# A change to a kernel

A Trainium2 kernel in Tile for eight cores. Each change is traced through the code before it is run; then its result is given, and at the end why.

## The inputs

From the reference program:

~~~python
kernel_name = 'mk_xattn_ffn_d1_seqx_r2_eda8ad'
~~~

The reference program's inputs, by name, type and shape, before any split over the cores:

~~~text
x: bfloat16 [2, 2048, 512]
ctx_1024: bfloat16 [2, 77, 512]
L0_xattn_Wq: bfloat16 [512, 512]
L0_xattn_Wk: bfloat16 [512, 512]
L0_xattn_Wv: bfloat16 [512, 512]
L0_xattn_Wp: bfloat16 [512, 512]
L0_xattn_bp: bfloat16 [512]
L0_xattn_lq1: bfloat16 [16]
L0_xattn_lk1: bfloat16 [16]
L0_xattn_lq2: bfloat16 [16]
L0_xattn_lk2: bfloat16 [16]
L0_xattn_subln_w: bfloat16 [32]
L0_ffn_gate_w: bfloat16 [8, 512]
L0_ffn_w_gate: bfloat16 [8, 2048, 512]
L0_ffn_w_up: bfloat16 [8, 2048, 512]
L0_ffn_w_down: bfloat16 [8, 512, 2048]
~~~

## The kernel

This version passes the check below.

~~~python
import math
import concourse.bass as bass
from concourse import mybir
from concourse.kernels.custom_comms.mesh import (
    tile_mesh_allgather_device,
    tile_mesh_alltoall_device,
    tile_mesh_reducescatter_device,
)
F32 = mybir.dt.float32
BF = mybir.dt.bfloat16
I32 = mybir.dt.int32
I16 = mybir.dt.int16
ALU = mybir.AluOpType
ACTF = mybir.ActivationFunctionType
AX = mybir.AxisListType
GROUPS = [list(range(8))]
LAM_INIT = 0.8 - 0.6 * math.exp(-0.3 * 4)
EPS = 1e-5
C8 = ("core_a", "core_b", "hbm")
def input_shard_spec():
    return {
        "x": (None, C8, None),
        "L0_ffn_w_gate": (C8, None, None),
        "L0_ffn_w_up": (C8, None, None),
        "L0_ffn_w_down": (C8, None, None),
    }
def kernel(tc, ins, outs):
    nc = tc.nc
    out = outs[0]
    with (
        tc.sbuf_pool(name="const", bufs=1) as cp,
        tc.sbuf_pool(name="work", bufs=2) as wp,
        tc.sbuf_pool(name="one", bufs=1) as op,
        tc.psum_pool(name="psum", bufs=3) as pp,
    ):
        Kernel(tc, nc, ins, out, cp, wp, op, pp).run()
class Kernel:
    def __init__(self, tc, nc, ins, out, cp, wp, op, pp):
        self.tc, self.nc, self.ins, self.out = tc, nc, ins, out
        self.cp, self.wp, self.op, self.pp = cp, wp, op, pp
    def big(self, dt=F32, n=1024, name="big"):
        return self.pp.tile([128, n], dt, tag="big", bufs=2, name=name)
    def sm(self, n=512, dt=F32, name="sm"):
        return self.pp.tile([128, n], dt, tag="sm", bufs=2, name=name)
    def rt(self, n=512, dt=F32, name="rt"):
        return self.pp.tile([128, n], dt, tag="rt", bufs=2, name=name)
    def run(self):
        self.nc.scalar.preload_act_table_set("natural_log_exp_and_others")
        self.idx, self.gt, self.xint, self.xnt, self.pt, self.rows, self.vaug = {}, {}, {}, {}, {}, {}, {}
        self.x2 = [[None, None], [None, None]]
        self.xn2 = [None, None]
        self.afft = [None, None]
        self.load()
        self.consts()
        self.ctx_t()
        self.att_q(0)
        self.keys(0)
        self.att_s(0)
        self.prep()
        self.att_o(0)
        self.exchange(0)
        self.consts_route()
        self.route(0)
        self.gather(0)
        self.att_q(1)
        self.keys(1)
        self.att_s(1)
        self.att_o(1)
        self.exchange(1)
        self.route(1)
        self.gather(1)
        self.ffn(0)
        self.ffn(1)
    def load(self):
        nc, cp, ins = self.nc, self.cp, self.ins
        self.xs = [cp.tile([128, 2, 512], BF, name=f"x{b}") for b in range(2)]
        self.ctx = cp.tile([77, 2, 512], BF, name="ctx")
        wall = self.op.tile([128, 4, 4, 512], BF, name="wall", tag="b16", bufs=3)
        self.wt = {n: wall[:, i, :, :] for i, n in enumerate(["Wq", "Wk", "Wv", "Wp"])}
        def ldx(b):
            nc.sync.dma_start(out=self.xs[b][:], in_=ins["x"][b, :, :].rearrange("(p j) d -> p j d", j=2))
        def ldw(n):
            nc.sync.dma_start_transpose(out=self.wt[n], in_=ins["L0_xattn_" + n][:, :])
        nc.scalar.dma_start(out=self.ctx[:], in_=ins["ctx_1024"].rearrange("b k d -> k b d"))
        self.gw = cp.tile([8, 512], BF, name="gw")
        nc.scalar.dma_start(out=self.gw[:], in_=ins["L0_ffn_gate_w"][:, :])
        ldx(0)
        ldw("Wk")
        ldw("Wq")
        ldw("Wv")
        ldx(1)
        self.bp = cp.tile([1, 512], BF, name="bp")
        nc.sync.dma_start(out=self.bp[:], in_=ins["L0_xattn_bp"][:].unsqueeze(0))
        self.lv = cp.tile([1, 4, 16], BF, name="lv")
        for i, n in enumerate(["lq1", "lk1", "lq2", "lk2"]):
            nc.sync.dma_start(out=self.lv[:, i, :], in_=ins["L0_xattn_" + n][:].unsqueeze(0))
        self.sub = cp.tile([1, 32], BF, name="sub")
        nc.sync.dma_start(out=self.sub[:], in_=ins["L0_xattn_subln_w"][:].unsqueeze(0))
        ldw("Wp")
        self.wg = cp.tile([128, 4, 2048], BF, name="wg")
        self.wu = cp.tile([128, 4, 2048], BF, name="wu")
        self.wd = cp.tile([128, 16, 512], BF, name="wd")
        nc.sync.dma_start_transpose(out=self.wg[:], in_=ins["L0_ffn_w_gate"][0, :, :])
        nc.sync.dma_start_transpose(out=self.wu[:], in_=ins["L0_ffn_w_up"][0, :, :])
        nc.sync.dma_start_transpose(out=self.wd[:], in_=ins["L0_ffn_w_down"][0, :, :])
        self.agd = [nc.dram_tensor(f"agd{b}", [1024, 1024], BF) for b in range(2)]
        self.dense = [[nc.dram_tensor(f"dense{b}{h}", [2048, 256], BF) for h in range(2)] for b in range(2)]
        self.zero = cp.tile([128, 512], BF, name="zero")
        nc.gpsimd.memset(self.zero[:], 0.0)
        for b in range(2):
            for h in range(2):
                nc.sync.dma_start(out=self.dense[b][h][:, :].rearrange("(p f) d -> p (f d)", p=128).rearrange("p (g e) -> p g e", e=512),
                                  in_=self.zero[:].unsqueeze(1).broadcast_to([128, 8, 512]))
    def consts(self):
        nc, cp = self.nc, self.cp
        idf = cp.tile([128, 128], BF, name="idf")
        nc.gpsimd.memset(idf[:], 0.0)
        nc.gpsimd.affine_select(out=idf[:], in_=idf[:], compare_op=ALU.not_equal, fill=1.0,
                                base=0, pattern=[[-1, 128]], channel_multiplier=1)
        self.ident = idf
        self.maskk = cp.tile([96, 6], BF, name="maskk")
        nc.gpsimd.memset(self.maskk[:], 1.0)
        nc.gpsimd.affine_select(out=self.maskk[:], in_=self.maskk[:], compare_op=ALU.is_ge, fill=0.0,
                                base=0, pattern=[[-16, 6]], channel_multiplier=1)
        nc.gpsimd.affine_select(out=self.maskk[:], in_=self.maskk[:], compare_op=ALU.is_ge, fill=0.0,
                                base=15, pattern=[[16, 6]], channel_multiplier=-1)
        self.kaug = []
        for b in range(2):
            k = cp.tile([128, 6, 6, 77], BF, name=f"kaug{b}")
            nc.scalar.activation(out=k[96:128, :, :, :].rearrange("p c h k -> p (c h) k")[:, 0:32, :],
                                 in_=idf[96:128, 96:128].unsqueeze(2).broadcast_to([32, 32, 77]),
                                 func=ACTF.Copy, scale=-1.0)
            self.kaug.append(k)
        self.qaug = []
        for b in range(2):
            q = cp.tile([128, 6, 256], BF, name=f"qaug{b}")
            eng = nc.gpsimd
            eng.memset(q[0:96, 5, :], 0.0)
            eng.memset(self.kaug[b][0:96, 5, 0:2, :], 0.0)
            self.qaug.append(q)
        self.ones = cp.tile([128, 128], BF, name="ones")
        nc.gpsimd.memset(self.ones[:], 1.0)
    def consts_route(self):
        nc, cp = self.nc, self.cp
        self.ones1 = cp.tile([128, 128], BF, name="ones1")
        nc.gpsimd.memset(self.ones1[:], 1.0)
        nc.gpsimd.memset(self.ones1[0:1, :], 0.0)
        self.tri = cp.tile([128, 128], BF, name="tri")
        nc.gpsimd.memset(self.tri[:], 1.0)
        nc.gpsimd.affine_select(out=self.tri[:], in_=self.tri[:], compare_op=ALU.is_ge, fill=0.0,
                                base=0, pattern=[[1, 128]], channel_multiplier=-1)
        self.iotap = cp.tile([128, 1], F32, name="iotap")
        nc.gpsimd.iota(self.iotap[:], pattern=[[0, 1]], base=0, channel_multiplier=1,
                       allow_small_or_imprecise_dtypes=True)
        self.iota1 = cp.tile([128, 128], BF, name="iota1")
        nc.gpsimd.iota(self.iota1[:], pattern=[[1, 128]], base=1, channel_multiplier=0,
                       allow_small_or_imprecise_dtypes=True)
        self.k128 = cp.tile([128, 5], F32, name="k128")
        nc.gpsimd.iota(self.k128[:], pattern=[[128, 5]], base=0, channel_multiplier=0,
                       allow_small_or_imprecise_dtypes=True)
        self.lin1 = cp.tile([128, 1], F32, name="lin1")
        nc.gpsimd.tensor_scalar(out=self.lin1[:], in0=self.iotap[:], scalar1=1.0 / 128, scalar2=1.0, op0=ALU.mult, op1=ALU.add)
        self.thr0 = cp.tile([128, 1], I32, name="thr0")
        nc.gpsimd.iota(self.thr0[:], pattern=[[0, 1]], base=127 << 23, channel_multiplier=-(1 << 23))
        w0 = cp.tile([128, 1], I32, name="w0")
        nc.gpsimd.iota(w0[:], pattern=[[0, 1]], base=126 << 23, channel_multiplier=-(1 << 23))
        w0b = cp.tile([128, 1], I32, name="w0b")
        nc.gpsimd.tensor_scalar(out=w0b[:], in0=w0[:], scalar1=0.0, scalar2=None, op0=ALU.max)
        self.wpow = cp.tile([128, 128], BF, name="wpow")
        nc.gpsimd.tensor_scalar(out=self.wpow[:], in0=self.ones[:], scalar1=w0b[:].bitcast(F32), scalar2=None, op0=ALU.mult)
        self.v5 = []
        for b in range(2):
            v = cp.tile([128, 16, 5], BF, name=f"v5{b}")
            nc.gpsimd.iota(v[:, :, 0], pattern=[[128, 16]], base=0, channel_multiplier=0,
                           allow_small_or_imprecise_dtypes=True)
            nc.gpsimd.iota(v[:, :, 1], pattern=[[0, 16]], base=0, channel_multiplier=1,
                           allow_small_or_imprecise_dtypes=True)
            self.v5.append(v)
    def prep(self):
        nc, cp = self.nc, self.cp
        lp = cp.tile([1, 2, 16], F32, name="lp")
        for i in range(2):
            nc.vector.tensor_tensor(out=lp[:, i, :], in0=self.lv[:, 2 * i, :], in1=self.lv[:, 2 * i + 1, :], op=ALU.mult)
        ls = cp.tile([1, 2], F32, name="ls")
        nc.vector.tensor_reduce(out=ls[:], in_=lp[:], axis=AX.X, op=ALU.add)
        nc.scalar.activation(out=ls[:], in_=ls[:], func=ACTF.Exp)
        nl = cp.tile([1, 1], F32, name="nl")
        nc.vector.tensor_tensor(out=nl[:], in0=ls[:, 1:2], in1=ls[:, 0:1], op=ALU.subtract)
        nc.vector.tensor_scalar(out=nl[:], in0=nl[:], scalar1=-LAM_INIT, scalar2=None, op0=ALU.add)
        onesf = cp.tile([1, 128], F32, name="onesf")
        nc.vector.memset(onesf[:], 1.0)
        ps = self.sm()
        nc.tensor.matmul(ps[:, 0:1], lhsT=onesf[:], rhs=nl[:], start=True, stop=True)
        self.neglam = cp.tile([128, 1], F32, name="neglam")
        nc.vector.tensor_copy(out=self.neglam[:], in_=ps[:, 0:1])
        subr = cp.tile([1, 4, 32], F32, name="subr")
        nc.vector.tensor_scalar(out=subr[:], in0=self.sub[:].unsqueeze(1).broadcast_to([1, 4, 32]),
                                scalar1=1.0 - LAM_INIT, scalar2=None, op0=ALU.mult)
        ps = self.sm()
        nc.tensor.matmul(ps[:, 0:1], lhsT=subr[:].rearrange("a b c -> a (b c)"), rhs=onesf[:, 0:1], start=True, stop=True)
        self.subs = cp.tile([128, 1], F32, name="subs")
        nc.vector.tensor_copy(out=self.subs[:], in_=ps[:, 0:1])
        ps = self.sm(dt=BF)
        for d in range(4):
            nc.tensor.transpose(ps[:, d * 8:(d + 1) * 8], self.gw[:, d * 128:(d + 1) * 128], self.ident[0:8, 0:8])
        self.gwt = cp.tile([128, 4, 8], BF, name="gwt")
        nc.vector.tensor_copy(out=self.gwt[:].rearrange("p a b -> p (a b)"), in_=ps[:, 0:32])
    def ctx_t(self):
        nc, cp = self.nc, self.cp
        ctxt = self.ctxt = cp.tile([128, 4, 2, 77], BF, name="ctxt")
        for b in range(2):
            ps = self.sm(dt=BF)
            for d in range(4):
                nc.tensor.transpose(ps[:, d * 80:d * 80 + 77], self.ctx[:, b, d * 128:(d + 1) * 128],
                                    self.ident[0:77, 0:77])
            nc.scalar.copy(out=ctxt[:, :, b, :], in_=ps[:, 0:320].rearrange("p (d k) -> p d k", d=4)[:, :, 0:77])
    def keys(self, b):
        nc = self.nc
        for c in range(6):
            nh = 6 if c < 5 else 2
            rows = nh * 16
            ps = self.sm()
            for d in range(4):
                nc.tensor.matmul(ps[0:rows, 0:77], lhsT=self.wt["Wk"][:, d, c * 96:c * 96 + rows],
                                 rhs=self.ctxt[:, d, b, :], start=d == 0, stop=d == 3)
            src = ps
            eng = nc.vector
            if b == 1 or c == 4:
                src = self.wp.tile([96, 77], BF, name="ks")
                nc.scalar.copy(out=src[0:rows, :], in_=ps[0:rows, 0:77])
                eng = nc.gpsimd
            eng.tensor_tensor(
                out=self.kaug[b][0:rows, c, 0:nh, :],
                in0=src[0:rows, 0:77].unsqueeze(1).broadcast_to([rows, nh, 77]),
                in1=self.maskk[0:rows, 0:nh].unsqueeze(2).broadcast_to([rows, nh, 77]), op=ALU.mult)
    def values(self, b):
        nc = self.nc
        v = self.cp.tile([77, 16, 33], BF, name=f"vaug{b}")
        ps = self.sm()
        for d in range(4):
            nc.tensor.matmul(ps[0:77, :], lhsT=self.ctxt[:, d, b, :], rhs=self.wt["Wv"][:, d, :], start=d == 0, stop=d == 3)
        nc.scalar.copy(out=v[:, :, 0:32], in_=ps[0:77, :].rearrange("p (h d) -> p h d", d=32))
        nc.gpsimd.memset(v[:, :, 32:33], 1.0)
        self.vaug[b] = v
    def layernorm(self, src, dst, name):
        nc, wp = self.nc, self.wp
        st = wp.tile([128, 6], F32, name=name + "st")
        nc.vector.bn_stats(out=st[:], in_=src)
        mv = wp.tile([128, 2], F32, name=name + "mv")
        nc.vector.bn_aggr(out=mv[:], in_=st[:])
        rs = wp.tile([128, 1], F32, name=name + "rs")
        nc.vector.tensor_scalar(out=rs[:], in0=mv[:, 1:2], scalar1=EPS, scalar2=None, op0=ALU.add)
        nc.scalar.activation(out=rs[:], in_=rs[:], func=ACTF.Ln)
        nc.scalar.activation(out=rs[:], in_=rs[:], func=ACTF.Exp, scale=-0.5)
        nc.vector.tensor_scalar(out=dst, in0=src, scalar1=mv[:, 0:1], scalar2=rs[:, 0:1],
                                op0=ALU.subtract, op1=ALU.mult)
    def transpose4(self, src, dst, scale=None, ps=None, act=False):
        nc = self.nc
        if ps is None:
            ps = self.sm(dt=BF)
        for d in range(4):
            nc.tensor.transpose(ps[:, d * 128:(d + 1) * 128], src[:, d * 128:(d + 1) * 128], self.ident[:])
        v = ps[:].rearrange("p (d t) -> p d t", d=4)
        if act:
            nc.scalar.activation(out=dst, in_=v, func=ACTF.Copy, scale=1.0 if scale is None else scale)
        elif scale is None:
            nc.vector.tensor_copy(out=dst, in_=v)
        else:
            nc.vector.tensor_scalar(out=dst, in0=v, scalar1=scale, scalar2=None, op0=ALU.mult)
    def att_q(self, b):
        nc, wp = self.nc, self.wp
        x = self.xs[b]
        xnt = wp.tile([128, 4, 256], BF, name="xnt")
        for j in range(2):
            xn = wp.tile([128, 512], BF, name="xn")
            self.layernorm(x[:, j, :], xn[:], "ln1")
            self.transpose4(xn, xnt[:, :, j * 128:(j + 1) * 128])
        self.xnt[b] = xnt
    def att_s(self, b):
        nc, wp = self.nc, self.wp
        qa, ka, xnt = self.qaug[b], self.kaug[b], self.xnt[b]
        for c in range(6):
            rows = 96 if c < 5 else 32
            ps = self.sm()
            for d in range(4):
                nc.tensor.matmul(ps[0:rows, 0:256], lhsT=self.wt["Wq"][:, d, c * 96:c * 96 + rows],
                                 rhs=xnt[:, d, :], start=d == 0, stop=d == 3)
            nc.scalar.activation(out=qa[0:rows, c, :], in_=ps[0:rows, 0:256], func=ACTF.Copy, scale=0.25)
        for j in range(2):
            mx = wp.tile([128, 32], BF, name="mx")
            for g in range(3):
                ps = self.big()
                for i in range(2):
                    c = 2 * g + i
                    n = 462 if c < 5 else 154
                    nc.tensor.matmul(ps[:, i * 512:i * 512 + n], lhsT=qa[0:96, c, j * 128:(j + 1) * 128],
                                     rhs=ka[0:96, c, :, :].rearrange("p h k -> p (h k)")[:, 0:n], start=True, stop=True)
                if g < 2:
                    nc.vector.tensor_reduce(
                        out=mx[:, g * 12:(g + 1) * 12].rearrange("p (a h) -> p a h", a=2),
                        in_=ps[:].rearrange("p (a f) -> p a f", a=2)[:, :, 0:462].rearrange("p a (h k) -> p a h k", h=6),
                        axis=AX.X, op=ALU.max)
                else:
                    nc.vector.tensor_reduce(out=mx[:, 24:30], in_=ps[:, 0:462].rearrange("p (h k) -> p h k", h=6),
                                            axis=AX.X, op=ALU.max)
                    nc.vector.tensor_reduce(out=mx[:, 30:32], in_=ps[:, 512:512 + 154].rearrange("p (h k) -> p h k", h=2),
                                            axis=AX.X, op=ALU.max)
            if j == 0:
                self.values(b)
            pm = self.sm(dt=BF)
            nc.tensor.transpose(pm[96:128, 0:128], mx[:], self.ident[:])
            nc.scalar.copy(out=qa[96:128, :, j * 128:(j + 1) * 128],
                           in_=pm[96:128, 0:128].unsqueeze(1).broadcast_to([32, 6, 128]))
        pt = self.op.tile([77, 32, 256], BF, name="pt", tag="b16", bufs=3)
        for g in range(8):
            ps = self.big()
            for i in range(4):
                h = 4 * g + i
                c, hh = h // 6, h % 6
                nc.tensor.matmul(ps[0:77, i * 256:(i + 1) * 256], lhsT=ka[:, c, hh, :], rhs=qa[:, c, :],
                                 start=True, stop=True, skip_group_check=True)
            nc.scalar.activation(out=pt[:, 4 * g:4 * g + 4, :].rearrange("p a f -> p (a f)"), in_=ps[0:77, :], func=ACTF.Exp)
        self.pt[b] = pt
    def att_o(self, b):
        nc, wp, cp = self.nc, self.wp, self.cp
        x, pt = self.xs[b], self.pt[b]
        xn2 = cp.tile([128, 2, 512], BF, name=f"xn2_{b}")
        self.xn2[b] = xn2
        xn2t = wp.tile([128, 4, 256], BF, name="xn2t")
        atts = []
        for j in range(2):
            att = wp.tile([128, 512], BF, name="att")
            atts.append(att)
            for half in range(2):
                ps = self.big()
                pv = ps[:].rearrange("p (k f) -> p k f", k=2)[:, :, 0:264].rearrange("p k (h a d) -> p k h a d", h=4, a=2)
                for kk in range(2):
                    for hh in range(4):
                        hv = half * 8 + kk * 4 + hh
                        for a in range(2):
                            o = kk * 512 + (hh * 2 + a) * 33
                            nc.tensor.matmul(ps[:, o:o + 33], lhsT=pt[:, a * 16 + hv, j * 128:(j + 1) * 128],
                                             rhs=self.vaug[b][:, hv, :], start=True, stop=True, skip_group_check=True)
                s1 = pv[:, :, :, 0, 32]
                s2 = pv[:, :, :, 1, 32]
                r2 = wp.tile([128, 2, 4], F32, name="r2")
                nc.vector.reciprocal(out=r2[:], in_=s2)
                cc = wp.tile([128, 2, 4], F32, name="cc")
                nc.vector.scalar_tensor_tensor(out=cc[:], in0=s1, scalar=self.neglam[:, 0:1], in1=r2[:],
                                               op0=ALU.mult, op1=ALU.mult)
                u = wp.tile([128, 2, 4, 32], F32, name="u")
                nc.vector.tensor_tensor(out=u[:], in0=pv[:, :, :, 1, 0:32],
                                        in1=cc[:].unsqueeze(3).broadcast_to([128, 2, 4, 32]), op=ALU.mult)
                nc.vector.tensor_tensor(out=u[:], in0=u[:], in1=pv[:, :, :, 0, 0:32], op=ALU.add)
                sq = wp.tile([128, 8, 32], F32, name="sq", bufs=1)
                uf = u[:].rearrange("p k h d -> p (k h) d")
                nc.scalar.activation(out=sq[:], in_=uf, func=ACTF.Square)
                ms = wp.tile([128, 8], F32, name="ms")
                nc.vector.tensor_reduce(out=ms[:], in_=sq[:], axis=AX.X, op=ALU.add)
                e1 = wp.tile([128, 2, 4], F32, name="e1")
                nc.scalar.activation(out=e1[:], in_=s1, func=ACTF.Square, scale=math.sqrt(EPS))
                nc.vector.scalar_tensor_tensor(out=ms[:], in0=ms[:], scalar=1.0 / 32, in1=e1[:].rearrange("p k h -> p (k h)"),
                                               op0=ALU.mult, op1=ALU.add)
                nc.scalar.activation(out=ms[:], in_=ms[:], func=ACTF.Ln)
                nc.scalar.activation(out=ms[:], in_=ms[:], func=ACTF.Exp, scale=-0.5)
                nc.vector.tensor_tensor(out=att[:, half * 256:(half + 1) * 256].rearrange("p (h d) -> p h d", d=32),
                                        in0=uf, in1=ms[:].unsqueeze(2).broadcast_to([128, 8, 32]), op=ALU.mult)
        for j in range(2):
            attt = wp.tile([128, 4, 128], BF, name="attt")
            self.transpose4(atts[j], attt[:], scale=self.subs[:, 0:1], act=True)
            py = self.sm()
            for d in range(4):
                nc.tensor.matmul(py[:], lhsT=attt[:, d, :], rhs=self.wt["Wp"][:, d, :], start=d == 0, stop=False)
            nc.tensor.matmul(py[:], lhsT=self.ones[0:1, :], rhs=self.bp[:], start=False, stop=True)
            x2 = cp.tile([128, 512], F32, name=f"x2_{b}_{j}")
            nc.vector.tensor_tensor(out=x2[:], in0=py[:], in1=x[:, j, :], op=ALU.add)
            self.x2[b][j] = x2
        for j in range(2):
            self.layernorm(self.x2[b][j][:], xn2[:, j, :], "ln2")
            self.transpose4(xn2[:, j, :], xn2t[:, :, j * 128:(j + 1) * 128], act=True)
        pl = self.sm()
        for j in range(2):
            for d in range(4):
                nc.tensor.matmul(pl[:, j * 8:(j + 1) * 8], lhsT=xn2t[:, d, j * 128:(j + 1) * 128], rhs=self.gwt[:, d, :],
                                 start=d == 0, stop=d == 3, skip_group_check=True)
        lg = pl[:, 0:16].rearrange("p (j e) -> p j e", j=2)
        nm = wp.tile([128, 2], F32, name="nm")
        nc.vector.tensor_reduce(out=nm[:], in_=lg, axis=AX.X, op=ALU.max)
        ex = wp.tile([128, 2, 8], F32, name="ex")
        nc.vector.tensor_tensor(out=ex[:], in0=lg, in1=nm[:].unsqueeze(2).broadcast_to([128, 2, 8]), op=ALU.subtract)
        nc.scalar.activation(out=ex[:], in_=ex[:], func=ACTF.Exp)
        sm = wp.tile([128, 2], F32, name="sme")
        nc.vector.tensor_reduce(out=sm[:], in_=ex[:], axis=AX.X, op=ALU.add)
        nc.vector.reciprocal(out=sm[:], in_=sm[:])
        nc.vector.tensor_tensor(out=ex[:], in0=ex[:], in1=sm[:].unsqueeze(2).broadcast_to([128, 2, 8]), op=ALU.mult)
        sp = wp.tile([128, 2, 8, 3], BF, name="sp")
        nc.vector.tensor_copy(out=sp[:, :, :, 0], in_=ex[:])
        r1 = wp.tile([128, 2, 8], F32, name="r1")
        nc.vector.tensor_tensor(out=r1[:], in0=ex[:], in1=sp[:, :, :, 0], op=ALU.subtract)
        nc.vector.tensor_copy(out=sp[:, :, :, 1], in_=r1[:])
        nc.vector.tensor_tensor(out=sp[:, :, :, 2], in0=r1[:], in1=sp[:, :, :, 1], op=ALU.subtract)
        pa = self.sm(dt=BF)
        for j in range(2):
            nc.tensor.transpose(pa[0:24, j * 128:(j + 1) * 128], sp[:, j, :, :].rearrange("p e s -> p (e s)"), self.ident[:])
        af = cp.tile([24, 256], BF, name=f"afft{b}")
        nc.vector.tensor_copy(out=af[:].rearrange("p (t j) -> p j t", j=2),
                              in_=pa[0:24, 0:256].rearrange("p (j t) -> p j t", j=2))
        self.afft[b] = af
    def exchange(self, b):
        tc, cp = self.tc, self.cp
        rows = cp.tile([3, 8, 256], BF, name=f"rows{b}")
        tile_mesh_alltoall_device(tc, rows[:], self.afft[b][:], "R (S s) t -> S s R t", sizes={"s": 3}, replica_groups=GROUPS)
        tile_mesh_allgather_device(tc, self.agd[b][:, :], self.xn2[b][:].rearrange("p j d -> p (j d)"),
                                   "R p f -> S (R p) f", replica_groups=GROUPS)
        self.rows[b] = rows
    def route(self, b):
        nc, wp, cp = self.nc, self.wp, self.cp
        rows = self.rows[b][:].rearrange("s r t -> s (r t)")
        abc = self.op.tile([128, 2048], F32, name="abc")
        for k in range(4):
            ps = self.rt()
            nc.tensor.matmul(ps[:], lhsT=self.ones[0:3, :], rhs=rows[:, k * 512:(k + 1) * 512], start=True, stop=True)
            if k % 2:
                nc.scalar.copy(out=abc[:, k * 512:(k + 1) * 512], in_=ps[:])
            else:
                nc.vector.tensor_copy(out=abc[:, k * 512:(k + 1) * 512], in_=ps[:])
        pc = self.rt()
        for c in range(16):
            nc.tensor.matmul(pc[:, c * 3:(c + 1) * 3], lhsT=rows[:, c * 128:(c + 1) * 128], rhs=self.ident[0:3, 0:3],
                             start=True, stop=True, skip_group_check=True)
        pcv = pc[:, 0:48].rearrange("p (c s) -> p c s", s=3)
        v5 = self.v5[b]
        nc.vector.tensor_copy(out=v5[:, :, 2:5], in_=pcv)
        acol = wp.tile([128, 16], F32, name="acol")
        nc.vector.tensor_reduce(out=acol[:], in_=pcv, axis=AX.X, op=ALU.add)
        junk = self.op.tile([128, 2, 1024], BF, name="junk")
        lo = None
        t = self.thr0[:].bitcast(F32)
        step = None
        for k in range(4):
            cnt = wp.tile([128, 1], F32, name="cnt")
            nc.vector.tensor_scalar(out=junk[:, 0, :], in0=abc[:, 0:1024], scalar1=t, scalar2=0.0, op0=ALU.is_ge, op1=ALU.add,
                                    accum_out=cnt[:])
            sg = wp.tile([128, 1], F32, name="sgn")
            nc.scalar.activation(out=junk[:, 1, :], in_=abc[:, 1024:2048], func=ACTF.Sign, scale=-1.0, bias=t, accum_out=sg[:])
            if k == 1 or k == 2:
                nst = wp.tile([128, 1], F32, name="step")
                nc.vector.tensor_scalar(out=nst[:], in0=step[:], scalar1=1.0 / 128, scalar2=None, op0=ALU.mult)
                base = wp.tile([128, 1], F32, name="base")
                nc.vector.tensor_scalar(out=base[:], in0=self.iotap[:], scalar1=nst[:, 0:1], scalar2=lo[:, 0:1],
                                        op0=ALU.mult, op1=ALU.add)
            lim = wp.tile([128, 1], F32, name="lim")
            nc.vector.tensor_scalar(out=lim[:], in0=cnt[:], scalar1=2.0, scalar2=1024.0 - 1023.0, op0=ALU.mult, op1=ALU.add)
            val = wp.tile([128, 1], BF, name="val")
            nc.vector.tensor_tensor(out=val[:], in0=sg[:], in1=lim[:], op=ALU.is_le)
            pn = self.rt()
            nc.tensor.matmul(pn[:, 0:1], lhsT=(self.wpow if k == 0 else self.ones1)[:], rhs=val[:], start=True, stop=True)
            if k < 3:
                nt = wp.tile([128, 1], F32, name="thr")
                if k == 0:
                    nc.vector.tensor_tensor(out=nt[:], in0=pn[:, 0:1], in1=self.lin1[:], op=ALU.mult)
                else:
                    nc.vector.tensor_scalar(out=nt[:], in0=pn[:, 0:1], scalar1=step[:, 0:1], scalar2=base[:, 0:1],
                                            op0=ALU.mult, op1=ALU.add)
                t = nt[:, 0:1]
            nlo = wp.tile([128, 1], F32, name="lo")
            if k == 0:
                nc.vector.tensor_copy(out=nlo[:], in_=pn[:, 0:1])
                step = wp.tile([128, 1], F32, name="step")
                nc.vector.tensor_scalar(out=step[:], in0=nlo[:], scalar1=1.0 / 128, scalar2=None, op0=ALU.mult)
            else:
                nc.vector.tensor_scalar(out=nlo[:], in0=pn[:, 0:1], scalar1=step[:, 0:1], scalar2=lo[:, 0:1],
                                        op0=ALU.mult, op1=ALU.add)
                if k < 3:
                    step = nst
            lo = nlo
        mask = wp.tile([128, 16], BF, name="mask")
        nc.vector.tensor_scalar(out=mask[:], in0=acol[:], scalar1=1.0 + 2.0 ** -22, scalar2=lo[:, 0:1], op0=ALU.mult, op1=ALU.is_ge)
        inc = wp.tile([128, 16], F32, name="inc")
        nc.vector.tensor_tensor_scan(out=inc[:], data0=self.ones[:, 0:16], data1=mask[:], initial=0.0,
                                     op0=ALU.mult, op1=ALU.add)
        ee = wp.tile([128, 16], BF, name="ee")
        nc.vector.tensor_tensor(out=ee[:], in0=inc[:], in1=mask[:], op=ALU.subtract)
        pq = self.rt()
        nc.tensor.matmul(pq[:, 0:16], lhsT=self.tri[:], rhs=mask[:], start=True, stop=False)
        nc.tensor.matmul(pq[:, 0:16], lhsT=self.ones[:], rhs=ee[:], start=False, stop=True)
        q = wp.tile([128, 16], F32, name="q")
        nc.vector.tensor_tensor(out=q[:], in0=pq[:, 0:16], in1=mask[:], op=ALU.mult)
        ge = wp.tile([128, 16, 5], BF, name="ge")
        nc.vector.tensor_tensor(out=ge[:], in0=q[:].unsqueeze(2).broadcast_to([128, 16, 5]),
                                in1=self.k128[:].unsqueeze(1).broadcast_to([128, 16, 5]), op=ALU.is_gt)
        ks = wp.tile([128, 16], F32, name="ksum")
        nc.vector.tensor_reduce(out=ks[:], in_=ge[:, :, 1:4], axis=AX.X, op=ALU.add)
        r = wp.tile([128, 16], F32, name="rr")
        nc.vector.scalar_tensor_tensor(out=r[:], in0=ks[:], scalar=-128.0, in1=q[:], op0=ALU.mult, op1=ALU.add)
        ohk = wp.tile([128, 16, 4], BF, name="ohk")
        nc.vector.tensor_tensor(out=ohk[:], in0=ge[:, :, 0:4], in1=ge[:, :, 1:5], op=ALU.subtract)
        vk = wp.tile([128, 16, 4, 5], BF, name="vk")
        nc.vector.tensor_tensor(out=vk[:], in0=ohk[:].unsqueeze(3).broadcast_to([128, 16, 4, 5]),
                                in1=v5[:].unsqueeze(2).broadcast_to([128, 16, 4, 5]), op=ALU.mult)
        pslot = self.rt()
        ohs = wp.tile([128, 16, 128], BF, name="oh", bufs=1)
        for c in range(16):
            nc.vector.tensor_scalar(out=ohs[:, c, :], in0=self.iota1[:], scalar1=r[:, c:c + 1], scalar2=None, op0=ALU.is_equal)
            nc.tensor.matmul(pslot[:, 0:20], lhsT=ohs[:, c, :], rhs=vk[:, c, :, :].rearrange("p k v -> p (k v)"),
                             start=c == 0, stop=c == 15)
        pv = pslot[:, 0:20].rearrange("p (k v) -> p k v", v=5)
        self.idx[b] = cp.tile([128, 4], I32, name=f"idx{b}")
        with nc.allow_low_precision("exact small integers"):
            nc.vector.tensor_reduce(out=self.idx[b][:], in_=pv[:, :, 0:2], axis=AX.X, op=ALU.add)
        self.gt[b] = cp.tile([128, 4], F32, name=f"gt{b}")
        nc.vector.tensor_reduce(out=self.gt[b][:], in_=pv[:, :, 2:5], axis=AX.X, op=ALU.add)
    def gather(self, b):
        nc, wp = self.nc, self.wp
        src = self.agd[b][:, :].rearrange("m (j d) -> (m j) d", j=2)
        self.xint[b] = self.op.tile([128, 4, 512], BF, name="xint", bufs=2)
        for k in range(4):
            xin = wp.tile([128, 512], BF, name="xin", bufs=4)
            nc.gpsimd.indirect_dma_start(out=xin[:], out_offset=None, in_=src,
                                         in_offset=bass.IndirectOffsetOnAxis(ap=self.idx[b][:, k:k + 1], axis=0))
            self.transpose4(xin, self.xint[b][:, :, k * 128:(k + 1) * 128], ps=self.rt(dt=BF))
    def ffn(self, b):
        nc, wp = self.nc, self.wp
        ht = self.op.tile([128, 16, 512], BF, name="ht", tag="b16", bufs=3)
        for i in range(16):
            ps = self.big()
            for w, o in ((self.wg, 0), (self.wu, 512)):
                for d in range(4):
                    nc.tensor.matmul(ps[:, o:o + 512], lhsT=w[:, d, i * 128:(i + 1) * 128], rhs=self.xint[b][:, d, :],
                                     start=d == 0, stop=d == 3)
            sg = wp.tile([128, 512], BF, name="sg", bufs=2)
            nc.scalar.activation(out=sg[:], in_=ps[:, 0:512], func=ACTF.Silu)
            nc.vector.tensor_tensor(out=ht[:, i, :], in0=ps[:, 512:1024], in1=sg[:], op=ALU.mult)
        rcv = self.op.tile([128, 2, 8, 512], BF, name="rcv", tag="b16", bufs=3)
        ev = self.op.tile([128, 2, 8, 512], BF, name="ev", tag="b16", bufs=3)
        for hf in range(2):
            for k in range(4):
                ps = self.sm()
                for i in range(16):
                    nc.tensor.matmul(ps[:, 0:256], lhsT=ht[:, i, k * 128:(k + 1) * 128],
                                     rhs=self.wd[:, i, hf * 256:(hf + 1) * 256], start=i == 0, stop=i == 15)
                y = wp.tile([128, 256], BF, name="y", bufs=2)
                nc.scalar.activation(out=y[:], in_=ps[:, 0:256], func=ACTF.Copy, scale=self.gt[b][:, k:k + 1])
                nc.gpsimd.indirect_dma_start(out=self.dense[b][hf][:, :],
                                             out_offset=bass.IndirectOffsetOnAxis(ap=self.idx[b][:, k:k + 1], axis=0),
                                             in_=y[:], in_offset=None)
            self.combine(b, hf, rcv[:, hf, :, :], ev[:, hf, :, :])
    def combine(self, b, hf, rcv, ev):
        nc, tc = self.nc, self.tc
        tile_mesh_alltoall_device(tc, rcv, self.dense[b][hf][:, :].rearrange("(m j) d -> m (j d)", j=2),
                                  "R (S p) f -> S p R f", replica_groups=GROUPS)
        ps = self.rt()
        for r in range(8):
            nc.tensor.matmul(ps[:], lhsT=self.ident[:], rhs=rcv[:, r, :], start=r == 0, stop=r == 7)
        o = self.op.tile([128, 512], BF, name="o", bufs=2)
        for j in range(2):
            nc.vector.tensor_tensor(out=o[:, j * 256:(j + 1) * 256], in0=ps[:, j * 256:(j + 1) * 256],
                                    in1=self.x2[b][j][:, hf * 256:(hf + 1) * 256], op=ALU.add)
        tile_mesh_allgather_device(tc, ev, o[:], "R p f -> S p R f", replica_groups=GROUPS)
        dst = self.out[b, :, hf * 256:(hf + 1) * 256].rearrange("(r p j) d -> p r j d", r=8, p=128)
        for r in range(8):
            nc.sync.dma_start(out=dst[:, r, :, :], in_=ev[:, r, :].rearrange("p (j d) -> p j d", j=2))
~~~

## The check

Each version is built for the chip and then run in the instruction-level simulator with its race detector on. The run must end, and the outputs must be finite and agree with the reference within bounds. A version can fail by a data race, a semaphore race, a deadlock, NaN or inf, wrong values, a read of memory that it has not written, or a refusal by the build. The simulator fills memory that was never written with NaN and refuses most reads of bytes that still belong to an earlier tile. Tile gives a tile its slot at its first write; tiles of one tag take their slots in the order in which the code first writes them, while other ready work may be reordered; a deadlock over slots is found when the kernel is built.

## Change 1, to the kernel above

~~~diff
--- before.py
+++ after.py
@@ -46,25 +46,30 @@
         return self.pp.tile([128, n], dt, tag="rt", bufs=2, name=name)
     def run(self):
         self.nc.scalar.preload_act_table_set("natural_log_exp_and_others")
-        self.idx, self.gt, self.xint, self.xnt, self.pt, self.rows, self.vaug = {}, {}, {}, {}, {}, {}, {}
+        self.idx, self.gt, self.xint, self.xnt, self.pt, self.rows, self.vaug, self.xn = {}, {}, {}, {}, {}, {}, {}, {}
         self.x2 = [[None, None], [None, None]]
         self.xn2 = [None, None]
         self.afft = [None, None]
         self.load()
-        self.consts()
+        with self.tc.manual_schedule(engines={mybir.EngineType.DVE}):
+            self.consts()
+            self.att_ln(0)
         self.ctx_t()
         self.att_q(0)
         self.keys(0)
         self.att_s(0)
+        self.att_exp(0)
         self.prep()
         self.att_o(0)
         self.exchange(0)
+        self.att_ln(1)
+        self.att_q(1)
+        self.keys(1)
+        self.att_s(1)
+        self.att_exp(1)
         self.consts_route()
         self.route(0)
         self.gather(0)
-        self.att_q(1)
-        self.keys(1)
-        self.att_s(1)
         self.att_o(1)
         self.exchange(1)
         self.route(1)
@@ -106,7 +111,6 @@
         self.agd = [nc.dram_tensor(f"agd{b}", [1024, 1024], BF) for b in range(2)]
         self.dense = [[nc.dram_tensor(f"dense{b}{h}", [2048, 256], BF) for h in range(2)] for b in range(2)]
         self.zero = cp.tile([128, 512], BF, name="zero")
-        nc.gpsimd.memset(self.zero[:], 0.0)
         for b in range(2):
             for h in range(2):
                 nc.sync.dma_start(out=self.dense[b][h][:, :].rearrange("(p f) d -> p (f d)", p=128).rearrange("p (g e) -> p g e", e=512),
@@ -124,22 +128,21 @@
                                 base=0, pattern=[[-16, 6]], channel_multiplier=1)
         nc.gpsimd.affine_select(out=self.maskk[:], in_=self.maskk[:], compare_op=ALU.is_ge, fill=0.0,
                                 base=15, pattern=[[16, 6]], channel_multiplier=-1)
-        self.kaug = []
-        for b in range(2):
-            k = cp.tile([128, 6, 6, 77], BF, name=f"kaug{b}")
-            nc.scalar.activation(out=k[96:128, :, :, :].rearrange("p c h k -> p (c h) k")[:, 0:32, :],
-                                 in_=idf[96:128, 96:128].unsqueeze(2).broadcast_to([32, 32, 77]),
-                                 func=ACTF.Copy, scale=-1.0)
-            self.kaug.append(k)
-        self.qaug = []
+        self.ones = cp.tile([128, 128], BF, name="ones")
+        nc.gpsimd.memset(self.ones[:], 1.0)
+        nc.gpsimd.memset(self.zero[:], 0.0)
+        self.kaug, self.qaug = [], []
         for b in range(2):
             q = cp.tile([128, 6, 256], BF, name=f"qaug{b}")
-            eng = nc.gpsimd
-            eng.memset(q[0:96, 5, :], 0.0)
-            eng.memset(self.kaug[b][0:96, 5, 0:2, :], 0.0)
+            nc.gpsimd.memset(q[0:96, 5, :], 0.0)
             self.qaug.append(q)
-        self.ones = cp.tile([128, 128], BF, name="ones")
-        nc.gpsimd.memset(self.ones[:], 1.0)
+            k = cp.tile([128, 6, 6, 77], BF, name=f"kaug{b}")
+            nc.gpsimd.memset(k[0:96, 5, 0:2, :], 0.0)
+            (nc.vector if b == 0 else nc.gpsimd).tensor_scalar(
+                out=k[96:128, :, :, :].rearrange("p c h k -> p (c h) k")[:, 0:32, :],
+                in0=idf[96:128, 96:128].unsqueeze(2).broadcast_to([32, 32, 77]),
+                scalar1=-1.0, scalar2=None, op0=ALU.mult)
+            self.kaug.append(k)
     def consts_route(self):
         nc, cp = self.nc, self.cp
         self.ones1 = cp.tile([128, 128], BF, name="ones1")
@@ -219,13 +222,13 @@
         for c in range(6):
             nh = 6 if c < 5 else 2
             rows = nh * 16
-            ps = self.sm()
+            ps = self.ab(b)
             for d in range(4):
                 nc.tensor.matmul(ps[0:rows, 0:77], lhsT=self.wt["Wk"][:, d, c * 96:c * 96 + rows],
                                  rhs=self.ctxt[:, d, b, :], start=d == 0, stop=d == 3)
             src = ps
             eng = nc.vector
-            if b == 1 or c == 4:
+            if b == 1:
                 src = self.wp.tile([96, 77], BF, name="ks")
                 nc.scalar.copy(out=src[0:rows, :], in_=ps[0:rows, 0:77])
                 eng = nc.gpsimd
@@ -236,7 +239,7 @@
     def values(self, b):
         nc = self.nc
         v = self.cp.tile([77, 16, 33], BF, name=f"vaug{b}")
-        ps = self.sm()
+        ps = self.ab(b)
         for d in range(4):
             nc.tensor.matmul(ps[0:77, :], lhsT=self.ctxt[:, d, b, :], rhs=self.wt["Wv"][:, d, :], start=d == 0, stop=d == 3)
         nc.scalar.copy(out=v[:, :, 0:32], in_=ps[0:77, :].rearrange("p (h d) -> p h d", d=32))
@@ -267,50 +270,51 @@
             nc.vector.tensor_copy(out=dst, in_=v)
         else:
             nc.vector.tensor_scalar(out=dst, in0=v, scalar1=scale, scalar2=None, op0=ALU.mult)
+    def ab(self, b, dt=F32):
+        return self.sm(dt=dt) if b == 0 else self.rt(dt=dt)
+    def att_ln(self, b):
+        x = self.xs[b]
+        self.xn[b] = []
+        for j in range(2):
+            xn = self.wp.tile([128, 512], BF, name="xn")
+            self.layernorm(x[:, j, :], xn[:], "ln1")
+            self.xn[b].append(xn)
     def att_q(self, b):
-        nc, wp = self.nc, self.wp
-        x = self.xs[b]
-        xnt = wp.tile([128, 4, 256], BF, name="xnt")
-        for j in range(2):
-            xn = wp.tile([128, 512], BF, name="xn")
-            self.layernorm(x[:, j, :], xn[:], "ln1")
-            self.transpose4(xn, xnt[:, :, j * 128:(j + 1) * 128])
-        self.xnt[b] = xnt
-    def att_s(self, b):
-        nc, wp = self.nc, self.wp
-        qa, ka, xnt = self.qaug[b], self.kaug[b], self.xnt[b]
+        nc, qa = self.nc, self.qaug[b]
+        xnt = self.wp.tile([128, 4, 256], BF, name="xnt")
+        for j in range(2):
+            self.transpose4(self.xn[b][j], xnt[:, :, j * 128:(j + 1) * 128], ps=self.ab(b, BF))
         for c in range(6):
             rows = 96 if c < 5 else 32
-            ps = self.sm()
+            ps = self.ab(b)
             for d in range(4):
                 nc.tensor.matmul(ps[0:rows, 0:256], lhsT=self.wt["Wq"][:, d, c * 96:c * 96 + rows],
                                  rhs=xnt[:, d, :], start=d == 0, stop=d == 3)
-            nc.scalar.activation(out=qa[0:rows, c, :], in_=ps[0:rows, 0:256], func=ACTF.Copy, scale=0.25)
+            if b == 0:
+                nc.scalar.activation(out=qa[0:rows, c, :], in_=ps[0:rows, 0:256], func=ACTF.Copy, scale=0.25)
+            else:
+                nc.vector.tensor_scalar(out=qa[0:rows, c, :], in0=ps[0:rows, 0:256], scalar1=0.25, scalar2=None, op0=ALU.mult)
+    def att_s(self, b):
+        nc, wp = self.nc, self.wp
+        qa, ka = self.qaug[b], self.kaug[b]
         for j in range(2):
             mx = wp.tile([128, 32], BF, name="mx")
-            for g in range(3):
-                ps = self.big()
-                for i in range(2):
-                    c = 2 * g + i
-                    n = 462 if c < 5 else 154
-                    nc.tensor.matmul(ps[:, i * 512:i * 512 + n], lhsT=qa[0:96, c, j * 128:(j + 1) * 128],
-                                     rhs=ka[0:96, c, :, :].rearrange("p h k -> p (h k)")[:, 0:n], start=True, stop=True)
-                if g < 2:
-                    nc.vector.tensor_reduce(
-                        out=mx[:, g * 12:(g + 1) * 12].rearrange("p (a h) -> p a h", a=2),
-                        in_=ps[:].rearrange("p (a f) -> p a f", a=2)[:, :, 0:462].rearrange("p a (h k) -> p a h k", h=6),
-                        axis=AX.X, op=ALU.max)
-                else:
-                    nc.vector.tensor_reduce(out=mx[:, 24:30], in_=ps[:, 0:462].rearrange("p (h k) -> p h k", h=6),
-                                            axis=AX.X, op=ALU.max)
-                    nc.vector.tensor_reduce(out=mx[:, 30:32], in_=ps[:, 512:512 + 154].rearrange("p (h k) -> p h k", h=2),
-                                            axis=AX.X, op=ALU.max)
+            for c in range(6):
+                nh = 6 if c < 5 else 2
+                ps = self.ab(b)
+                nc.tensor.matmul(ps[:, 0:nh * 77], lhsT=qa[0:96, c, j * 128:(j + 1) * 128],
+                                 rhs=ka[0:96, c, 0:nh, :].rearrange("p h k -> p (h k)"), start=True, stop=True)
+                nc.vector.tensor_reduce(out=mx[:, c * 6:c * 6 + nh], in_=ps[:, 0:nh * 77].rearrange("p (h k) -> p h k", h=nh),
+                                        axis=AX.X, op=ALU.max)
             if j == 0:
                 self.values(b)
-            pm = self.sm(dt=BF)
+            pm = self.ab(b, BF)
             nc.tensor.transpose(pm[96:128, 0:128], mx[:], self.ident[:])
             nc.scalar.copy(out=qa[96:128, :, j * 128:(j + 1) * 128],
                            in_=pm[96:128, 0:128].unsqueeze(1).broadcast_to([32, 6, 128]))
+    def att_exp(self, b):
+        nc = self.nc
+        qa, ka = self.qaug[b], self.kaug[b]
         pt = self.op.tile([77, 32, 256], BF, name="pt", tag="b16", bufs=3)
         for g in range(8):
             ps = self.big()
~~~

### Trace

1. Hunks in order.
- `run`: adds `self.xn`, wraps `consts` and `att_ln(0)` in `manual_schedule` for DVE, adds `att_exp`, and moves batch 1's query/key/score work ahead of `consts_route`/`route(0)`.
- `load`: drops `nc.gpsimd.memset(self.zero[:], 0.0)`; the four zeroing DMAs stay.
- `consts`: `ones` moves up, the `zero` memset appears here, and the `kaug` identity rows move from ScalarE to VectorE (b=0) and GpSimd (b=1).
- `keys`/`values`: PSUM tag by `self.ab(b)`; c==4 of batch 0 goes to VectorE.
- `att_ln`/`att_q`/`att_s`/`att_exp`: split. Scores go one chunk per bank through `ab`; batch 1's query scaling is on VectorE.

2. `run`, new names. `self.xn` is a dict set before any call. `att_ln(b)` sets `self.xn[b] = []` and appends two tiles; `att_q(b)` reads `self.xn[b][j]`. `att_ln(0)` precedes `att_q(0)`, and `att_ln(1)` precedes `att_q(1)`. `mybir` is imported at the top. The body of `manual_schedule` is not printed, so its acceptance is not shown here.

3. Can fixing the DVE order in that block make a cycle? DVE does the `kaug[0]` multiply, which needs `idf` from GpSimd. It then does bn_stats, bn_aggr and the EPS add, followed by the subtract/multiply, which needs the ScalarE Ln and Exp. Those ScalarE steps need only the EPS add in front of them. For j=1 the same chain repeats. The inputs are `xs[0]` from a DMA and `idf` from GpSimd, and neither waits on DVE. No cycle is visible.

4. `load`, the zeroing DMAs. What writes `self.zero` before they read it? The lines left are `self.zero = cp.tile([128, 512], BF, name="zero")`, followed directly by the loop with `in_=self.zero[:].unsqueeze(1).broadcast_to([128, 8, 512])`. Trips (b,h) = (0,0), (0,1), (1,0), (1,1) each read 128 × 512 BF and fill one `dense` tensor of 2048 × 256. The removed memset was the only write ahead of them. The new one is `nc.gpsimd.memset(self.zero[:], 0.0)` inside `consts`.

5. Is `consts` traced first? `run` has `self.load()` and, after it, `with self.tc.manual_schedule(...)` containing `self.consts()`. So the four reads are recorded first and the write later. Tile derives dependencies from the access history in that order: the memset is a later writer that must follow the reads (write after read). No read-after-write edge from the memset to the DMAs can arise. The order is therefore the wrong one on every schedule, not merely a loose one.

6. Could the tile hold something valid at that point? `cp` has bufs=1 and the name "zero" is used once, so no earlier tile of that tag supplies zeros. The tile gets its slot at its first write, which is the memset, so the first DMA reads a tile with no written bytes and perhaps no slot yet. The simulator's fill of such memory is NaN. The reads are real: the DMA source covers all 1024 bytes per partition.

7. Where would it go if the read were let through? `ffn` scatters only the 512 chosen rows into `dense[b][hf]`; the other rows keep whatever the zeroing left. `combine` moves all of `dense` by alltoall and sums eight ranks with `lhsT=self.ident[:]`, so NaN in any row would reach the outputs. The unwritten read comes far earlier than that.

8. `consts`, the remaining operands. `k[96:128, ...]` and `idf[96:128, 96:128]` both start at partition 96 and span 32 partitions of SBUF, legal for VectorE and GpSimd. The output is 36 head slots cut to 0:32, each 77 wide; the input broadcasts to [32, 32, 77]. The value is minus the identity, as before. `k[0:96, 5, 0:2, :]` is zeroed before `keys` writes rows 0:32 of chunk 5, so contraction rows 32:96 are zero.

9. `keys` and PSUM. For b=0, VectorE reads `ps` directly, all six chunks. For b=1, ScalarE copies to `ks` first and GpSimd reads `ks`, so GpSimd never has a PSUM operand, which the Trainium skill rules out. Tags: big 2 slots × 4 KiB = 4 banks, sm 2, rt 2, total 8 banks, the same count as before.

10. `att_s` by hand. c=0: nh=6, 462 fp32 columns = 1848 bytes, one bank; mx 0:6. c=3: mx 18:24. c=5: nh=2, 154 columns, mx 30:32. All 32 columns of `mx` are written before the transpose. `ka` rows 0:96 are written by `keys(b)`, called before `att_s(b)`; `qa` rows 0:96 by `att_q(b)`.

11. `att_exp` and slots. It reads `qa[96:128]`, filled for both j in `att_s`, and `self.vaug` is made at j==0. First writes of tag b16 remain `wall`, pt(0), pt(1), then `ht`: three slots, with `wall` freed after the last `Wp` use in `att_o(1)`, which needs no b16 slot after pt(1). The rt tag now serves batch 1's scores before `route(0)`; each of those tiles is drained by a ScalarE or VectorE read that does not need `route`. This suspicion ends without a fault.

12. Weighing. Steps 4–6 give a certain fault: the zeroing DMAs read `self.zero` before its only write, on every schedule. It is met at the start of the kernel, as an unwritten read. A refusal by the builder over a tile without a slot is a lesser possibility, and NaN in `dense` is the later consequence. The forecast is a failure by a read of memory never written.

Verdict before the run: it reads memory that it has not written, or goes out of bounds (chance of passing: 3 in 100).

### Result

The version read memory that it had not written, or went out of bounds.

~~~text
concourse.bass_interp.WorkerFailure: Worker process crashed during simulation: 1 (exit code 1), 2 (exit code 1), 3 (exit code 1), 4 (exit code 1), 5 (exit code 1), 6 (exit code 1), 7 (exit code 1), 8 (exit code 1)
Worker 1 raised RuntimeError: Attempt to read data for sbuf tensor zero_135 (id: 17) accessed memory that's uninitialized
(The other workers' errors are in this exception's `raised`, and on stderr.)
~~~

## Trying a fix

Steps 4 to 6 found this fault. The message's sbuf tensor zero_135 is `self.zero`: the first zeroing DMA in `load` reads it uninitialized, because change 1 moved its only memset into `consts`, which `run` calls afterwards. The repair must put that write ahead of the DMA loop.

~~~diff
--- before.py
+++ after.py
@@ -112,4 +112,5 @@
         self.dense = [[nc.dram_tensor(f"dense{b}{h}", [2048, 256], BF) for h in range(2)] for b in range(2)]
         self.zero = cp.tile([128, 512], BF, name="zero")
+        nc.gpsimd.memset(self.zero[:], 0.0)
         for b in range(2):
             for h in range(2):
@@ -131,5 +132,4 @@
         self.ones = cp.tile([128, 128], BF, name="ones")
         nc.gpsimd.memset(self.ones[:], 1.0)
-        nc.gpsimd.memset(self.zero[:], 0.0)
         self.kaug, self.qaug = [], []
         for b in range(2):
~~~

The memset is again recorded before the four DMAs, so each waits for it, and no second write to the tile remains in `consts`. SBUF and PSUM totals are unchanged by the patch. The remaining risk is a fault hidden so far: the body of `manual_schedule` is not printed, and batch 1's scores now share the rt slots with `route(0)`. The counts traced for both looked sound, so a pass is likely. Chance of passing: 87 in 100.

The patched version passed the check.

The pass confirms the cause: with the memset traced ahead of the four DMAs, the unwritten read is gone, in the simulator only, as the patched version was not run on a chip. The patch cures the fault by a true dependency. It gives up one part of the change, the later place of the `zero` memset in `consts`; the rest of the change stays. Moving the four DMAs behind the memset in `consts` would also record the write first. The cause blames the first DMA; the message does not say which of the four it was.

## Why change 1 failed

The deciding rule comes from Tile's trace order: outside loops, and without a manual dependency, Tile makes a read wait for its data only on writes recorded before it. A memset recorded after the DMAs is a later writer, and no schedule lets it feed them. Before the change, the memset just above the loop in `load` protected the same DMA lines.

A chip would meet the fault too, and its outputs would be wrong unless the unwritten bytes happened to be zero. `ffn` scatters at most 512 of the 2048 rows of each `dense` tensor, and `combine` sums all of it over eight ranks, so whatever SBUF held there would enter the outputs (not run).

The trace in hindsight. Steps 4 to 6 decided it. Step 10 is too broad, without effect on the forecast: for chunk 5 `keys` and `att_q` write only rows 0:32 of `ka` and `qa`, and rows 32:96 come from the memsets in `consts`. The recounts hold: 128 × 8 × 512 equals 2048 × 256; 462 fp32 columns are 1848 bytes; the PSUM tags make 4 + 2 + 2 = 8 banks.

Step 2 leaves `manual_schedule` open, its body being unprinted, and step 3 rests partly on that. The workers failed in simulation, so the build accepted this block and the refusal named in step 12 did not occur. The pass of the patched version settles, for the simulator, the doubts of steps 8 to 11 too. No run showed a second fault.

To carry over. When a change moves a tile's initializing write into another method, list the tile's reads in the call order of `run`, and check that the write is traced before the first of them; a later write only becomes a successor of the read.
